# A change to a kernel

A Trainium2 kernel in raw Bass. Each change is traced through the code before it is run; then its result is given, and at the end why.

## The inputs

From the reference program:

~~~python
kernel_name = 'mk_flamingo_gated_d2_seqx_r4_91c05a'
~~~

The reference program's inputs, by name, type and shape:

~~~text
x: float32 [16, 256, 256]
ctx_1024: float32 [16, 256, 256]
g_xattn: float32 [2]
g_ffn: float32 [2]
L0_xattn_W_q: float32 [256, 1024]
L0_xattn_W_k: float32 [256, 64]
L0_xattn_W_v: float32 [256, 64]
L0_xattn_W_o: float32 [1024, 256]
L0_ffn_U1: float32 [256, 64]
L0_ffn_V1: float32 [64, 1024]
L0_ffn_b1: float32 [1024]
L0_ffn_U2: float32 [1024, 64]
L0_ffn_V2: float32 [64, 256]
L0_ffn_b2: float32 [256]
L1_xattn_Wq: float32 [256, 256]
L1_xattn_bq: float32 [256]
L1_xattn_Wk: float32 [256, 256]
L1_xattn_bk: float32 [256]
L1_xattn_Wv: float32 [256, 256]
L1_xattn_bv: float32 [256]
L1_ffn_w_gate: float32 [1024, 256]
L1_ffn_w_up: float32 [1024, 256]
L1_ffn_w_down: float32 [256, 1024]
~~~

## The kernel

This version passes the check below. Parts that the changes do not touch are left out, as marked.

~~~python
from contextlib import ExitStack
import concourse.bass as bass
from concourse import mybir
F32 = mybir.dt.float32
F32R = mybir.dt.float32r
BF16 = mybir.dt.bfloat16
ALU = mybir.AluOpType
ACT = mybir.ActivationFunctionType
AXX = mybir.AxisListType.X
P = 128
LN_EPS = 1e-5
CLIP = 1e-5
# ... lines 13 to 15 left out
def nth(n):
    return n + CREDIT
def flamingo(nc, x, ctx, g_xattn, g_ffn, Wq0, Wk0, Wv0, Wo0, U1, V1, b1, U2, V2, b2,
             Wq1, bq1, Wk1, bk1, Wv1, bv1, Wg, Wu, Wd, out):
    NB, SEQ, D = x.shape
    DK = Wk0.shape[1]
    PAIRS = Wq0.shape[1] // (2 * DK)
    FF = V1.shape[1]
    TB = SEQ // P
    KD = D // P
    KF = FF // P
    NT = NB * TB
    assert (SEQ, D, DK, PAIRS) == (256, 256, 64, 8) and NB % 2 == 0
    with ExitStack() as whole:
        def sb(name, shape, dt=F32, scope=whole):
            return scope.enter_context(nc.sbuf_tensor(name, shape, dt))
        def sem(name):
            return whole.enter_context(nc.semaphore(name))
        bank = [whole.enter_context(nc.psum_tensor(f"bank{i}", [P, 512], F32)) for i in range(8)]
        x_all = sb("x_all", [P, NT, D])
        ident = sb("ident", [P, P])
# ... lines 37 to 40 left out
        pool_goes, dve_goes, sp_goes = sem("pool_goes"), sem("dve_goes"), sem("sp_goes")
        def counted(name):
            s = sem(name)
            credits.append(s)
            return s
        R = U1.shape[1]
        w_high, w_low = sem("w_high"), sem("w_low")
        wo_low = sem("wo_low")
        raw = sb("raw", [P, 3, KF * D])
        WkvR = sb("WkvR", [P, KD, 2 * DK])
        U1H, U1L = (sb(n, [P, KD, 2 * R], F32R) for n in ("U1H", "U1L"))
        V1H, V1L = (sb(n, [P, FF], F32R) for n in ("V1H", "V1L"))
        V2H, V2L = (sb(n, [P, D], F32R) for n in ("V2H", "V2L"))
# ... lines 54 to 61 stand in the diff
        w2_in = [sem(f"w2_in{i}") for i in range(4)]
# ... lines 63 to 68 stand in the diff
        part = sb("part", [P, 3])
        def magnitudes(act, i, unused):
            act.wait_ge(w4_in[i], 16)
            act.activation(unused[:, :], raw[:, i, :], ACT.Abs, accum_out=part[:, i:i + 1]).then_inc(t_part, 1)
# ... lines 73 to 75 left out
        fxn = sb("fxn", [P, CT, D])
# ... lines 77 to 88 left out
        def chunk_root(pool, c):
            pool.wait_ge(n_stats, nth(c + 1))
            pool.sem_inc(pool_goes, 1)
            pool.tensor_scalar(fve[:, :], fmv[:, :, 1], LN_EPS, 1.0, ALU.add, ALU.mult).then_inc(n_eps, 1)
            pool.wait_ge(n_eps, nth(c + 1))
            pool.tensor_tensor(frs[:, :], fve[:, :], half[:, 0:CT], ALU.pow).then_inc(n_rstd, 1)
        def chunk_normalise(dve, c):
            dve.wait_ge(n_rstd, nth(c + 1))
            dve.wait_ge(f_xT, nth(c))
            for t in range(CT):
                i = dve.tensor_scalar(fxn[:, t, :], x_all[:, c * CT + t, :], fmv[:, t, 0:1], frs[:, t:t + 1],
                                      ALU.subtract, ALU.mult)
            i.then_inc(n_xn, 1)
        ctx3 = sb("ctx3", [P, 2, TB, D])
        mxc, mxn = sb("mxc", [P, TB, D]), sb("mxn", [P, TB, D])
# ... lines 104 to 108 left out
        def batch_stats(dve, b):
            dve.wait_ge(m_xn, nth(b))
# ... lines 111 to 116 left out
        def batch_normalise(pool, b):
# ... lines 118 to 120 left out
            pool.tensor_scalar(mve[:, :], mmv[:, :, 1], LN_EPS, 1.0, ALU.add, ALU.mult).then_inc(m_eps, 1)
            pool.wait_ge(m_eps, nth(b + 1))
            pool.tensor_tensor(mrs[:, :], mve[:, :], half[:, 0:TB], ALU.pow).then_inc(m_rstd, 1)
            pool.tensor_tensor(mxc[:, :, :], x_b, mmv[:, :, 0:1].to_broadcast([P, TB, D]), ALU.subtract).then_inc(m_xc, 1)
# ... lines 125 to 130 stand in the diff
            pool.tensor_tensor(x_b, x_b, gbv[:, :].unsqueeze(1).to_broadcast([P, TB, D]),
                               ALU.add).then_inc(m_bias, 1)
        p1 = ExitStack()
        WqH, WqL = (sb(n, [P, KD, 2 * DK * PAIRS], F32R, p1) for n in ("WqH", "WqL"))
        WoH, WoL = (sb(n, [P, PAIRS, D], F32R, p1) for n in ("WoH", "WoL"))
# ... lines 136 to 139 left out
        V2R = sb("V2R", [P, D], F32, p1)
        def flat(w):
            return w[:, :, :].rearrange("p a b -> p (a b)")
        splits = [(flat(WkvR), flat(WkvH), flat(WkvL), w_in[0], 32),
                  (raw[:, 0, :], flat(WqH), flat(WqL), w_in[1], 16),
                  (raw[:, 1, :], flat(WoH), flat(WoL), w_in[2], 16),
# ... lines 146 to 152 stand in the diff
            act.wait_ge(landed, n)
            act.activation(high, src, ACT.Copy).then_inc(w_high, 1)
        def low_part(eng, i):
            src, high, low, landed, n = splits[i]
            eng.wait_ge(w_high, i + 1)
            eng.tensor_tensor(low, src, high.bitcast(F32), ALU.subtract).then_inc(wo_low if i == WO else w_low, 1)
        x_in = [sem("x_in0"), sem("x_in1")]
        ctx_in = [sem("ctx_in0"), sem("ctx_in1")]
        stats_done, var_eps, rstd_done, xc_done, xn_done = (counted(n) for n in (
            "stats_done", "var_eps", "rstd_done", "xc_done", "xn_done"))
        xT_mm, xT_high, xT_low = counted("xT_mm"), counted("xT_high"), counted("xT_low")
        cT_mm, cT_high, cT_low = counted("cT_mm"), counted("cT_high"), counted("cT_low")
        kv_mm, kv_high, kv_low, v_mm, v_done = (counted(n) for n in ("kv_mm", "kv_high", "kv_low", "v_mm", "v_done"))
        q_mm, q_high, q_low = counted("q_mm"), counted("q_high"), counted("q_low")
        s_mm, max_done, exp_done, inv_done, norm_done = (counted(n) for n in (
            "s_mm", "max_done", "exp_done", "inv_done", "norm_done"))
        pT_mm, pT_even, pT_odd = counted("pT_mm"), counted("pT_even"), counted("pT_odd")
        pv_mm, o_high, o_low = counted("pv_mm"), counted("o_high"), counted("o_low")
        wo_mm, x_done = counted("wo_mm"), counted("x_done")
        first_credits = list(credits)
        credits.clear()
        n_stats, n_eps, n_rstd, n_xn, n_bias = (counted(n) for n in ("n_stats", "n_eps", "n_rstd", "n_xn", "n_bias"))
        f_xT, f_xTH, f_xTL = counted("f_xT"), counted("f_xTH"), counted("f_xTL")
        f_p, f_pH, f_pL = counted("f_p"), counted("f_pH"), counted("f_pL")
        f_h, f_gelu, f_q, f_qH, f_qL = (counted(n) for n in ("f_h", "f_gelu", "f_q", "f_qH", "f_qL"))
        f_v, f_res = counted("f_v"), counted("f_res")
# ... lines 179 to 185 stand in the diff
        t_ones, t_part, t_total, t_mean, t_quant, t_clip, t_turn, t_act, t_dve, t_rnd = (sem(n) for n in (
            "t_ones", "t_part", "t_total", "t_mean", "t_quant", "t_clip", "t_turn", "t_act", "t_dve", "t_rnd"))
        z_stats, z_eps, z_rstd, z_xn, z_max, z_dq, z_qa, z_qb = (counted(n) for n in (
            "z_stats", "z_eps", "z_rstd", "z_xn", "z_max", "z_dq", "z_qa", "z_qb"))
        z_dq0, z_deq, z_h2, z_nm, z_rd = (counted(n) for n in ("z_dq0", "z_deq", "z_h2", "z_nm", "z_rd"))
        z_zd = counted("z_zd")
        z_xT, z_xTs, z_g, z_u, z_silu, z_h, z_hmax, z_hdq = (counted(n) for n in (
            "z_xT", "z_xTs", "z_g", "z_u", "z_silu", "z_h", "z_hmax", "z_hdq"))
        z_ha, z_hb, z_hT, z_hTs, z_d, z_res = (counted(n) for n in ("z_ha", "z_hb", "z_hT", "z_hTs", "z_d", "z_res"))
# ... lines 195 to 197 left out
        ctx_sb = sb("ctx_sb", [P, 2, TB, D], F32, p1)
        xc, xn = sb("xc", [P, TB, D], F32, p1), sb("xn", [P, TB, D], F32, p1)
# ... lines 200 to 203 left out
        xTH, xTL = (sb(n, [P, 2, KD, SEQ], F32R, p1) for n in ("xTH", "xTL"))
        cTH, cTL = (sb(n, [P, KD, SEQ], F32R, p1) for n in ("cTH", "cTL"))
        kH, kL = (sb(n, [P, 2, SEQ], F32R, p1) for n in ("kH", "kL"))
        vT_sb = sb("vT_sb", [P, SEQ], F32, p1)
        v_sb = sb("v_sb", [P, 2, TB * DK], F32, p1)
        q_st = sb("q_st", [P, 2, 2, SEQ], F32R, p1)
# ... lines 210 to 234 left out
        with nc.Block() as block:
            @block.sync
            def _(sp):
# ... lines 238 to 258 left out
                for i, w in enumerate((Wq1, Wk1, Wv1)):
                    sp.dma_start(w3R[i][:, :, :], wq_view(w)).then_inc(w3_in[i], 16)
                sp.dma_start(bqT[:, :], bq1.rearrange("(j p) -> p j", p=P), allow_slow_non_contiguous=True).then_inc(w3_in[3], 16)
                sp.dma_start(bkT[:, :], bk1.rearrange("(j p) -> p j", p=P), allow_slow_non_contiguous=True).then_inc(w3_in[3], 16)
                sp.dma_start(gbv[:, :], bv1.partition_broadcast(P)).then_inc(w3_in[3], 16)
# ... lines 264 to 266 left out
                sp.wait_ge(w_low, WQ + 1)
# ... lines 268 to 271 left out
                sp.wait_ge(w3_in[3], 48)
            @block.gpsimd
            def _(pool):
                def root(b):
                    pool.wait_ge(stats_done, nth(b + 1))
                    pool.sem_inc(pool_goes, 1)
                    pool.tensor_scalar(vare[:, :], meanvar[:, :, 1], LN_EPS, 1.0, ALU.add, ALU.mult).then_inc(var_eps, 1)
                    pool.wait_ge(var_eps, nth(b + 1))
                    pool.tensor_tensor(rstd[:, :], vare[:, :], half[:, 0:TB], ALU.pow).then_inc(rstd_done, 1)
                def layernorm(b):
# ... lines 282 to 284 left out
                    pool.tensor_tensor(xc[:, :, :], x_all[:, bass.ds(b * TB, TB), :],
                                       meanvar[:, :, 0:1].to_broadcast([P, TB, D]), ALU.subtract).then_inc(xc_done, 1)
                    pool.wait_ge(xc_done, nth(b + 1))
                    pool.tensor_tensor(xn[:, :, :], xc[:, :, :], rstd[:, :].unsqueeze(2).to_broadcast([P, TB, D]),
                                       ALU.mult).then_inc(xn_done, 1)
                def normalise(b0, p, h):
# ... lines 291 to 294 left out
                    pool.tensor_scalar(probs[:, r, P:BLK], probs[:, r, P:BLK], rowinv[:, r, 1:2], 1.0,
                                       ALU.mult, ALU.mult).then_inc(norm_done, 1)
# ... lines 297 to 305 left out
                pool.memset(ident[:, :], 0.0).then_inc(const_done, 1)
# ... lines 307 to 318 left out
                pool.tensor_copy(ident16[:, :], ident[:, :]).then_inc(const_bf16, 1)
# ... lines 320 to 327 left out
                pool.wait_ge(w3_in[3], 48)
                pool.tensor_scalar(gbv[:, :], gbv[:, :], gates[:, 1:2], 1.0, ALU.mult, ALU.mult).then_inc(biases_scaled, 1)
            @block.scalar
            def _(act):
                def xT(b, par):
                    act.wait_ge(xT_mm, nth(b + 1))
                    act.activation(xTH[:, par, :, :], prep_bank[:, :].rearrange("p (k n) -> p k n", k=KD), ACT.Copy).then_inc(xT_high, 1)
                def cT(b):
                    act.wait_ge(cT_mm, nth(b + 1))
                    act.activation(cTH[:, :, :], prep_bank[:, :].rearrange("p (k n) -> p k n", k=KD), ACT.Copy).then_inc(cT_high, 1)
                def kv(b, par):
# ... lines 339 to 342 left out
                    act.activation(vT_sb[DK:P, :], prep_bank[DK:P, 0:SEQ], ACT.Copy).then_inc(kv_high, 1)
                def v(b, par):
                    act.wait_ge(v_mm, nth(b + 1))
                    act.activation(v_sb[:, par, :], prep_bank[:, SEQ:SEQ + TB * DK], ACT.Copy).then_inc(v_done, 1)
                def q(b0, p):
                    act.wait_ge(q_mm, nth(b0 * PAIRS + p + 1))
                    for h in range(2):
                        rows = slice(h * DK, h * DK + DK)
                        act.activation(q_st[rows, p % 2, h, :], q_bank[rows, 0:SEQ], ACT.Copy,
                                       scale=DK ** -0.5).then_inc(q_high, 1)
                def exp(b0, p, h):
# ... lines 354 to 356 left out
                    act.activation(probs[:, r, 0:P], probs[:, r, 0:P], ACT.Exp, bias=negmax[:, r, 0:1], scale=-1.0,
                                   accum_out=rowsum[:, r, 0:1])
                    act.activation(probs[:, r, P:BLK], probs[:, r, P:BLK], ACT.Exp, bias=negmax[:, r, 1:2], scale=-1.0,
                                   accum_out=rowsum[:, r, 1:2]).then_inc(exp_done, 1)
                def pT(b0, p):
                    act.wait_ge(pT_mm, nth((b0 * PAIRS + p) * 2 + 2))
                    act.activation(probsT[:, p % 2, 1, :], pT_bank[1][:, 0:BLK], ACT.Copy).then_inc(pT_odd, 1)
                def o(b0, p):
                    act.wait_ge(pv_mm, nth(b0 * PAIRS + p + 1))
                    act.activation(oH[:, p % 2, :], o_bank[:, 0:SEQ], ACT.Copy).then_inc(o_high, 1)
# ... lines 367 to 403 left out
            def _(dve):
                def stats(b, par):
                    dve.wait_ge(x_in[par], 16 * (b // 2 + 1) if isinstance(b, int) else (b - par) * 8 + 16)
# ... lines 407 to 413 left out
                def low(sem_high, n, dst, src, high, sem_low):
                    dve.wait_ge(sem_high, nth(n))
                    dve.tensor_tensor(dst, src, high.bitcast(F32), ALU.subtract).then_inc(sem_low, 1)
# ... lines 417 to 422 left out
                def kv(b, par):
                    dve.wait_ge(kv_high, nth(b + 1))
                    for h in range(2):
                        rows = slice(h * DK, h * DK + DK)
                        i = dve.tensor_tensor(kL[rows, par, :], prep_bank[0:DK, 0:SEQ], kH[0:DK, par, :].bitcast(F32), ALU.subtract)
                    i.then_inc(kv_low, 1)
                def q(b0, p):
                    for h in range(2):
                        rows, other = slice(h * DK, h * DK + DK), slice((1 - h) * DK, (1 - h) * DK + DK)
                        dve.wait_ge(q_high, nth((b0 * PAIRS + p) * 2 + h + 1))
                        dve.scalar_tensor_tensor(out=q_st[other, p % 2, h, :], in0=q_bank[rows, 0:SEQ], scalar=DK ** -0.5,
                                                 in1=q_st[rows, p % 2, h, :].bitcast(F32), op0=ALU.mult,
                                                 op1=ALU.subtract).then_inc(q_low, 1)
                def rowmax(b0, p, h):
# ... lines 437 to 443 left out
                    dve.tensor_tensor_reduce(probs[:, r, P:BLK], s_bank[h][:, SEQ:2 * SEQ], mask[:, :], -1.0, -MASKED * 10,
                                             ALU.add, ALU.min, negmax[:, r, 1:2]).then_inc(max_done, 1)
# ... lines 446 to 454 left out
                def residual(b):
                    dve.wait_ge(wo_mm, nth((b + 1) * PAIRS))
                    dve.scalar_tensor_tensor(out=x_all[:, bass.ds(b * TB, TB), :].rearrange("p t d -> p (t d)"),
                                             in0=wo_bank[:, :], scalar=gates[:, 0:1],
                                             in1=x_all[:, bass.ds(b * TB, TB), :].rearrange("p t d -> p (t d)"),
                                             op0=ALU.mult, op1=ALU.add).then_inc(x_done, 1)
# ... lines 461 to 503 left out
            def _(pe):
# ... lines 505 to 514 left out
                def cT(b, par):
                    pe.wait_ge(ctx_in[par], 16 * (b // 2 + 1) if isinstance(b, int) else (b - par) * 8 + 16)
# ... lines 517 to 595 left out
                def step(b0, r):
# ... lines 597 to 609 left out
                    if there(b0, r):
                        if isinstance(b0, int) and b0 * PAIRS + r == 0:
# ... lines 612 to 624 left out
                pe.wait_ge(w_low, WKV + 1)
                kv(0)
                v(0)
                pe.wait_ge(w_low, WQ + 1)
                loop(pe, step)
        p1.close()
        ternary = [sb(n, [P, KF * D], BF16) for n in ("wgQ", "wuQ", "wdQ")]
        wmean = sb("wmean", [P, 3])
        wscale = sb("wscale", [P, 3])
        dmean = sb("dmean", [P, 1])
        ones = sb("ones", [P, P])
        p2 = ExitStack()
        fxH, fxL = (sb(n, [P, KD, CH], F32R, p2) for n in ("fxH", "fxL"))
# ... lines 638 to 643 stand in the diff
                step(0, k)
            with eng.Fori(0, (NC - 4) // 2) as it:
                for k in range(1, 3):
                    step(it * 2, k)
            for k in range(1, 5):
                step(NC - 4, k)
        def inside(c0, k, n):
            return not isinstance(c0, int) or 0 <= c0 + k < n
        def done_before(c0, k):
            return isinstance(c0, int) and c0 + k == 0
        with nc.Block() as block:
# ... lines 655 to 659 left out
            def _(pool):
                def step(c0, k):
                    if inside(c0, k + 2, NC) and not done_before(c0, k + 2):
                        chunk_root(pool, c0 + k + 2)
                    if inside(c0, k + 1, NC):
                        c = c0 + k + 1
                        pool.wait_ge(n_xn, nth(c + 1))
                        pool.tensor_tensor(tiles(c), tiles(c), gb2[:, :].unsqueeze(1).to_broadcast([P, CT, D]),
                                           ALU.add).then_inc(n_bias, 1)
                    if isinstance(c0, int) and c0 > 0 and k <= 3:
                        i = k - 1
                        pool.wait_ge(t_mean, 3)
                        pool.tensor_scalar(raw[:, i, :], raw[:, i, :], wscale[:, i:i + 1], ROUND, ALU.mult, ALU.add).then_inc(t_quant, 1)
                        pool.wait_ge(t_quant, 2 * i + 1)
                        pool.tensor_scalar(ternary[i][:, :], raw[:, i, :], -ROUND, 1.0, ALU.add, ALU.mult).then_inc(t_quant, 1)
# ... lines 675 to 678 left out
            def _(dve):
                def step(c0, k):
                    if inside(c0, k - 1, NC):
                        c = c0 + k - 1
                        dve.wait_ge(f_qH, nth(c + 1))
                        dve.tensor_tensor(fqL[:, :], qq_bank[:, :], fqH[:, :].bitcast(F32), ALU.subtract).then_inc(f_qL, 1)
                    if inside(c0, k + 1, NC) and not done_before(c0, k + 1):
                        chunk_normalise(dve, c0 + k + 1)
                    if inside(c0, k - 1, NC):
                        c = c0 + k - 1
                        dve.wait_ge(n_bias, nth(c + 1))
                        for j in range(2):
                            dve.wait_ge(f_v, nth(2 * c + j + 1))
                            dve.scalar_tensor_tensor(out=tiles(c, 2 * j, 2).rearrange("p t d -> p (t d)"), in0=y_bank[j][:, :],
                                                     scalar=gates[:, 2:3], in1=tiles(c, 2 * j, 2).rearrange("p t d -> p (t d)"),
                                                     op0=ALU.mult, op1=ALU.add).then_inc(f_res, 1)
                    if inside(c0, k + 2, NC) and not done_before(c0, k + 2):
                        chunk_stats(dve, c0 + k + 2)
                    if inside(c0, k + 1, NC):
                        c = c0 + k + 1
                        for j in range(KD):
                            dve.wait_ge(f_xTH, nth(KD * c + j + 1))
                            dve.tensor_tensor(fxL[:, j, :], x_bank[j][:, :], fxH[:, j, :].bitcast(F32), ALU.subtract).then_inc(f_xTL, 1)
# ... lines 702 to 708 stand in the diff
                        dve.reciprocal(wscale[:, :], wmean[:, :]).then_inc(t_mean, 1)
                        dve.tensor_scalar(dmean[:, :], wmean[:, 2:3], gates[:, 3:4], None, ALU.mult).then_inc(t_mean, 1)
                    if isinstance(c0, int) and c0 + k == NC - 1:
# ... lines 712 to 714 left out
            def _(act):
                def gelu(c, f):
                    act.wait_ge(f_h, nth(KF * c + f + 1))
                    act.activation(fh[:, f % 4, :], h_bank[f % 2][:, :], ACT.Gelu_apprx_tanh, bias=b1T[:, f:f + 1]).then_inc(f_gelu, 1)
                def step(c0, k):
                    if inside(c0, k - 1, NC):
                        act.wait_ge(f_q, nth(c0 + k))
                        act.activation(fqH[:, :], qq_bank[:, :], ACT.Copy).then_inc(f_qH, 1)
                    for f in range(KF):
                        if inside(c0, k, NC):
                            gelu(c0 + k, f)
                        if f == 3 and inside(c0, k + 1, NC):
# ... lines 727 to 737 stand in the diff
            def _(pe):
                def turn(c):
                    pe.wait_ge(n_xn, nth(c + 1))
                    pe.wait_ge(f_xTL, nth(KD * c))
                    for j in range(KD):
                        for t in range(CT):
                            i = pe.transpose(x_bank[j][:, t * P:(t + 1) * P], fxn[:, t, j * P:(j + 1) * P], ident[:, :])
# ... lines 745 to 759 left out
                    pe.matmul(h_bank[f % 2][:, :], V1H[:, cols], fps[:, par, :], start=True, stop=False)
                    pe.matmul(h_bank[f % 2][:, :], V1L[:, cols], fps[:, par, :], start=False, stop=True).then_inc(f_h, 1)
                def down2(c, f):
# ... lines 763 to 768 stand in the diff
                    if f == KF - 2:
                        i.then_inc(f_q, 1)
                def up2(c):
                    pe.wait_ge(f_qL, nth(c + 1))
                    for j in range(2):
                        pe.wait_ge(f_res, nth(2 * (c - 1) + j + 1))
                        for t in range(2):
                            cols = slice((2 * j + t) * P, (2 * j + t + 1) * P)
                            n = 0
                            for a, w in ((fqH, V2H), (fqH, V2L), (fqL, V2H)):
# ... lines 779 to 784 stand in the diff
                            up1(c0 + k, k % 2, f)
                            if f % 2 and f >= 3:
                                down2(c0 + k, f - 3)
# ... lines 788 to 798 stand in the diff
                        pe.wait_ge(t_ones, 1)
                        pe.wait_ge(t_part, 3)
                        pe.matmul(y_bank[1][:, 0:3], ones[:, :], part[:, :], start=True, stop=True).then_inc(t_total, 1)
                loop2(pe, step)
        p2.close()
# ... lines 804 to 810 stand in the diff
        asum = sb("asum", [P, TB], F32, p3)
# ... lines 812 to 818 stand in the diff
            with eng.Fori(0, (NB - 4) // 4) as it:
                for k in range(4):
                    step(it * 4, k)
            for k in range(4):
                step(NB - 4, k)
        def halves(t):
            return t[:, :].rearrange("p (k n) -> p k n", k=2)
        with nc.Block() as block:
# ... lines 827 to 834 left out
            def _(pool):
                def step(b0, k):
                    if inside(b0, k + 3, NB) and not done_before(b0, k + 3):
                        batch_normalise(pool, b0 + k + 3)
                    if isinstance(b0, int) and b0 > 0 and k >= 1:
# ... lines 840 to 843 left out
            def _(act):
                def step(b0, k):
                    b, par = b0 + k, k % 2
                    if inside(b0, k + 2, NB):
                        act.wait_ge(a_xT, nth(b + 3))
                        act.activation(axH[:, par, :, :], halves(xT_b), ACT.Copy).then_inc(a_xTH, 1)
# ... lines 850 to 874 stand in the diff
                def low(dst, src, high, done):
                    dve.tensor_tensor(dst, src, high.bitcast(F32), ALU.subtract).then_inc(done, 1)
                def low_biased(n, sem_high, dst, src, bias, high, done):
                    for m in range(KD):
                        dve.wait_ge(sem_high, nth(n + KD))
                        dve.scalar_tensor_tensor(out=dst[:, m, :], in0=src[:, m * SEQ:(m + 1) * SEQ], scalar=bias[:, m:m + 1],
                                                 in1=high[:, m, :].bitcast(F32), op0=ALU.add, op1=ALU.subtract).then_inc(done, 1)
                def step(b0, k):
                    b, par = b0 + k, k % 2
                    if inside(b0, k + 3, NB) and not done_before(b0, k + 3):
                        batch_stats(dve, b + 3)
                    if inside(b0, k + 2, NB):
                        dve.wait_ge(a_xTH, nth(b + 3))
# ... lines 888 to 899 stand in the diff
                        for t in range(TB):
                            dve.scalar_tensor_tensor(out=x_all[:, b * TB + t, :], in0=o_b[:, t * D:(t + 1) * D], scalar=ainv[:, t:t + 1],
# ... lines 902 to 910 stand in the diff
                        dve.wait_ge(a_inv, nth(2 * (b + 1) + 1))
                        dve.tensor_scalar(ainv[:, :], ainv[:, :], gates[:, 1:2], None, ALU.mult).then_inc(a_inv, 1)
                        dve.wait_ge(a_inv, nth(2 * (b + 2)))
                loop3(dve, step)
            @block.tensor
            def _(pe):
                def turn(dst, src):
                    for j in range(KD):
                        for t in range(TB):
                            i = pe.transpose(dst[:, j * SEQ + t * P:j * SEQ + (t + 1) * P], src[:, t, j * P:(j + 1) * P], ident[:, :])
                    return i
                def rows(dst, w, aH, aL, done):
                    for m in range(KD):
                        n = 0
                        for j in range(KD):
                            for wp, a in ((w[0], aH), (w[1], aH), (w[0], aL)):
                                i = pe.matmul(dst[:, m * SEQ:(m + 1) * SEQ], wp[:, j, m * P:(m + 1) * P], a[:, j, :],
                                              start=(n == 0), stop=(n == 3 * KD - 1))
                                n += 1
                    i.then_inc(done, 1)
                def by_token(dst, aH, aL, wH, wL, done):
                    for t in range(TB):
                        n = 0
                        for j in range(KD):
                            for a, w in ((aH, wH), (aH, wL), (aL, wH)):
                                i = pe.matmul(dst[:, t * SEQ:(t + 1) * SEQ], a[:, j, t * P:(t + 1) * P], w[:, j, :],
                                              start=(n == 0), stop=(n == 3 * KD - 1))
                                n += 1
                    i.then_inc(done, 1)
                def step(b0, k):
                    b, par = b0 + k, k % 2
                    nxt = 1 - par
                    if inside(b0, k + 2, NB):
                        pe.wait_ge(m_xn, nth(b + 3))
                        pe.wait_ge(a_xTL, nth(b + 2))
                        turn(xT_b, mxn).then_inc(a_xT, 1)
                        pe.wait_ge(c_in[par], 16 * ((b + 2) // 2 + 1) if isinstance(b, int) else (b0 + 2 + k - par) * 8 + 16)
# ... lines 948 to 958 stand in the diff
                        for j in range(TB):
                            for t in range(TB):
# ... lines 961 to 971 stand in the diff
                        pe.wait_ge(a_res, nth(TB * b))
                        for t in range(TB):
                            for j in range(TB):
                                i = pe.matmul(o_b[:, t * D:(t + 1) * D], apT[:, j, t * P:(t + 1) * P], av[:, j, :],
# ... lines 976 to 985 stand in the diff
        WgT, WuT = (sb(n, [P, KD, FF], BF16, p4) for n in ("WgT", "WuT"))
        WdT = sb("WdT", [P, KF, D], BF16, p4)
        rnd = sb("rnd", [P, 1], F32, p4)
# ... lines 989 to 996 left out
        zxn = sb("zxn", [P, 2, D], F32, p4)
        zxq = sb("zxq", [P, D], BF16, p4)
        zxT = sb("zxT", [P, KD, P], BF16, p4)
        zg, zh = sb("zg", [P, FF], F32, p4), sb("zh", [P, 2, FF], F32, p4)
        zd = sb("zd", [P, 2, D], F32, p4)
# ... lines 1002 to 1004 left out
        stored = [sem("stored0"), sem("stored1")]
        xq_bank, hT_bank, d_bank = bank[0], bank[5], bank[6:8]
# ... lines 1007 to 1016 left out
        with nc.Block() as block:
            @block.gpsimd
            def _(pool):
                def step(i0, k):
                    i = i0 + k
                    if inside(i0, k + 4, NT):
# ... lines 1023 to 1025 left out
                        pool.tensor_scalar(zve[:, :], zmv[:, 1:2], LN_EPS, 1.0, ALU.add, ALU.mult).then_inc(z_eps, 1)
# ... lines 1027 to 1030 left out
                        pool.tensor_scalar(znm[:, par:par + 1], zmv[:, 0:1], zrs[:, par:par + 1], -1.0, ALU.mult, ALU.mult).then_inc(z_nm, 1)
                    if inside(i0, k, NT):
# ... lines 1033 to 1035 left out
                        pool.tensor_scalar(zhq[:, k % 2, :], zh[:, k % 2, :], -ROUND, 1.0, ALU.add, ALU.mult).then_inc(z_hb, 1)
                        pool.wait_ge(z_res, nth(i - 3))
                        pool.sem_inc(pool_goes, 1)
                        pool.tensor_scalar(zrd[:, k % 4:k % 4 + 1], zhdq[:, :], dmean[:, 0:1], 1.0, ALU.mult, ALU.mult).then_inc(z_rd, 1)
                    if inside(i0, k - 2, NT):
                        pool.wait_ge(z_zd, nth(i - 1))
                        pool.sem_inc(pool_goes, 1)
                        pool.tensor_tensor(x_all[:, i - 2, :], x_all[:, i - 2, :], zd[:, k % 2, :], ALU.add).then_inc(z_res, 1)
                    if inside(i0, k + 3, NT):
# ... lines 1045 to 1047 left out
                        pool.tensor_scalar(zxn[:, par, :], zxn[:, par, :], zsc[:, 0:1], ROUND, ALU.mult, ALU.add).then_inc(z_qa, 1)
                        pool.wait_ge(z_h2, nth(2 * (n - 2)))
                        pool.sem_inc(pool_goes, 1)
                        pool.tensor_scalar(zdeq[:, par, :], wmean[:, 0:2], zdq[:, 0:1], 1.0, ALU.mult, ALU.mult).then_inc(z_deq, 1)
# ... lines 1052 to 1054 left out
                        pool.tensor_scalar(zxq[:, :], zxn[:, par, :], -ROUND, 1.0, ALU.add, ALU.mult).then_inc(z_qb, 1)
# ... lines 1056 to 1058 left out
            def _(act):
                def half_weight(w):
                    act.wait_ge(t_turn, 2 * w + 1)
                    act.activation(flat(turned[w])[:, 0:HALF], bank[1 + 2 * w][:, :].bitcast(BF16), ACT.Copy).then_inc(t_act, 1)
                def step(i0, k):
# ... lines 1064 to 1069 left out
                    if inside(i0, k + 1, NT):
                        for n in range(2):
# ... lines 1072 to 1074 left out
                            act.activation(zg[:, n * 512:(n + 1) * 512], bank[1 + n][:, :], ACT.Silu, scale=zdeq[:, (k + 1) % 2, 0:1]).then_inc(z_silu, 1)
                    if inside(i0, k, NT):
                        act.wait_ge(z_hdq, nth(i + 1))
                        act.activation(zh[:, k % 2, :], zh[:, k % 2, :], ACT.Identity, scale=zhsc[:, 0:1], bias=rnd[:, 0:1]).then_inc(z_ha, 1)
# ... lines 1079 to 1084 left out
                    if inside(i0, k + 3, NT):
# ... lines 1086 to 1088 left out
                        act.activation(zxn[:, par, :], x_all[:, i + 3, :], ACT.Identity, scale=zrs[:, par:par + 1],
                                       bias=znm[:, par:par + 1]).then_inc(z_xn, 1)
                    if inside(i0, k - 1, NT):
                        act.wait_ge(z_hT, nth(i))
                        act.wait_ge(z_d, nth(i - 1))
                        act.activation(zhT[:, :, :], hT_bank[:, :].bitcast(BF16).rearrange("p (k n) -> p k n", k=KF), ACT.Copy).then_inc(z_hTs, 1)
# ... lines 1095 to 1098 left out
            def _(dve):
                def step(i0, k):
# ... lines 1101 to 1108 left out
                    if isinstance(i0, int) and i == -4:
                        for w in range(3):
                            dve.wait_ge(t_turn, 2 * w + 2)
                            dve.tensor_copy(flat(turned[w])[:, HALF:2 * HALF], bank[2 + 2 * w][:, :].bitcast(BF16)).then_inc(t_dve, 1)
                    if one:
                        for n in range(2):
# ... lines 1115 to 1117 left out
                            dve.scalar_tensor_tensor(out=zh[:, (k + 1) % 2, n * 512:(n + 1) * 512], in0=bank[3 + n][:, :],
                                                     scalar=zdeq[:, (k + 1) % 2, 1:2], in1=zg[:, n * 512:(n + 1) * 512],
                                                     op0=ALU.mult, op1=ALU.mult).then_inc(z_h2, 1)
# ... lines 1121 to 1123 left out
                    if one:
                        dve.wait_ge(z_h2, nth(2 * (i + 2)))
                        dve.tensor_reduce(zhmax[:, :], zh[:, (k + 1) % 2, :], AXX, ALU.max, apply_absolute_value=True).then_inc(z_h, 1)
                    if three:
                        dve.wait_ge(z_xn, nth(i + 4))
                        dve.tensor_reduce(zamax[:, :], zxn[:, (k + 3) % 2, :], AXX, ALU.max, apply_absolute_value=True).then_inc(z_max, 1)
                    if one:
                        dve.wait_ge(z_h, nth(i + 2))
                        dve.wait_ge(z_rd, nth(i + 1))
                        dve.tensor_scalar(zhdq[:, :], zhmax[:, :], CLIP, 1.0 / QMAX, ALU.max, ALU.mult).then_inc(z_hmax, 1)
                    if three:
                        dve.wait_ge(z_max, nth(i + 4))
                        dve.wait_ge(z_deq, nth(i + 3))
                        dve.tensor_scalar(zdq[:, :], zamax[:, :], CLIP, 1.0 / QMAX, ALU.max, ALU.mult).then_inc(z_dq0, 1)
# ... lines 1138 to 1147 left out
            def _(pe):
                def wide(first, w, done, free, n_free):
                    for n in range(2):
# ... lines 1151 to 1154 left out
                        m.then_inc(done, 1)
# ... lines 1156 to 1183 left out
                for i in range(3):
                    for half_ in range(2):
                        for n in range(KF):
                            at = half_ * KF + n
                            rows, cols = (at % KF, at // KF) if i < 2 else (at % KD, at // KD)
# ... lines 1189 to 1229 left out
~~~

## The check

Each version is built for the chip and then run in the instruction-level simulator with its race detector on. The run must end, and the outputs must be finite and agree with the reference within bounds. A version can fail by a data race, a semaphore race, a deadlock, NaN or inf, wrong values, a read of memory that it has not written, or a refusal by the build. The simulator fills memory that was never written with NaN and refuses most reads of bytes that still belong to an earlier tile.

## Change 1, to the kernel above

~~~diff
--- before.py
+++ after.py
@@ -54,8 +54,11 @@
         U2s = sb("U2s", [P, KF, R])
         b1T = sb("b1T", [P, KF])
         gb2 = sb("gb2", [P, D])
-        w3 = [tuple(sb(n + part, [P, KD, D], F32R) for part in "HL") for n in ("wq3", "wk3", "wv3")]
+        wqkH, wqkL = (sb(n, [P, KD, D], F32R) for n in ("wqkH", "wqkL"))
+        wv3H, wv3L = (sb(n, [P, KD, D], F32R) for n in ("wv3H", "wv3L"))
         bqT, bkT = sb("bqT", [P, KD]), sb("bkT", [P, KD])
+        keyT = sb("keyT", [P, KD])
+        rowW, rowC = sb("rowW", [P, D]), sb("rowC", [P, 1])
         gbv = sb("gbv", [P, D])
         w3R = [sb(n, [P, KD, D]) for n in ("wq3R", "wk3R", "wv3R")]
         w_in = [sem(f"w_in{i}") for i in range(3)]
@@ -63,6 +66,8 @@
         w3_in = [sem(f"w3_in{i}") for i in range(4)]
         w4_in = [sem(f"w4_in{i}") for i in range(3)]
         biases_scaled = sem("biases_scaled")
+        u_T, u_qT, u_kT, u_mm, u_vec, u_high, u_low, u_vecs = (sem(n) for n in (
+            "u_T", "u_qT", "u_kT", "u_mm", "u_vec", "u_high", "u_low", "u_vecs"))
         const_done, const_bf16 = sem("const_done"), sem("const_bf16")
         CONSTS = 5
         gates_in, gates_done = sem("gates_in"), sem("gates_done")
@@ -125,6 +130,7 @@
             pool.wait_ge(m_rstd, nth(b + 1))
             pool.wait_ge(m_xc, nth(b + 1))
             pool.wait_ge(a_xT, nth(b))
+            pool.wait_ge(a_u, nth(TB * b))
             pool.sem_inc(pool_goes, 1)
             pool.tensor_tensor(mxn[:, :, :], mxc[:, :, :], mrs[:, :].unsqueeze(2).to_broadcast([P, TB, D]),
                                ALU.mult).then_inc(m_xn, 1)
@@ -146,7 +152,7 @@
                   (flat(U1R), flat(U1H), flat(U1L), w2_in[0], 32),
                   (V1R[:, :], V1H[:, :], V1L[:, :], w2_in[1], 32),
                   (V2R[:, :], V2H[:, :], V2L[:, :], w2_in[2], 32)] + [
-                  (flat(w3R[i]), flat(w3[i][0]), flat(w3[i][1]), w3_in[i], 16) for i in range(3)]
+                  (flat(w3R[2]), flat(wv3H), flat(wv3L), w3_in[2], 16)]
         WKV, WQ, WO, SECOND, THIRD = 0, 1, 2, 3, 6
         def high_part(act, i):
             src, high, low, landed, n = splits[i]
@@ -179,7 +185,7 @@
         m_stats, m_eps, m_rstd, m_xc, m_xn, m_bias = (counted(n) for n in (
             "m_stats", "m_eps", "m_rstd", "m_xc", "m_xn", "m_bias"))
         a_xT, a_xTH, a_xTL, a_cT, a_cTH, a_cTL = (counted(n) for n in ("a_xT", "a_xTH", "a_xTL", "a_cT", "a_cTH", "a_cTL"))
-        a_k, a_kH, a_kL, a_q, a_qH, a_qL, a_v, a_vb = (counted(n) for n in ("a_k", "a_kH", "a_kL", "a_q", "a_qH", "a_qL", "a_v", "a_vb"))
+        a_q, a_qH, a_qL, a_v, a_vb, a_u = (counted(n) for n in ("a_q", "a_qH", "a_qL", "a_v", "a_vb", "a_u"))
         a_s, a_max, a_bias, a_exp, a_inv, a_pT, a_pTs, a_o, a_res = (counted(n) for n in (
             "a_s", "a_max", "a_bias", "a_exp", "a_inv", "a_pT", "a_pTs", "a_o", "a_res"))
         c_in = [sem("c_in0"), sem("c_in1")]
@@ -638,6 +644,8 @@
         fps = sb("fps", [P, 2, CH], F32R, p2)
         fh = sb("fh", [P, 4, CH], F32, p2)
         fqH, fqL = (sb(n, [P, CH], F32R, p2) for n in ("fqH", "fqL"))
+        wqT, wkT = (sb(n, [P, KD, D], F32, p2) for n in ("wqT", "wkT"))
+        bkB = sb("bkB", [P, KD, P], F32, p2)
         x_bank, p_bank, h_bank, qq_bank, y_bank = bank[0:2], bank[2], bank[3:5], bank[5], bank[6:8]
         def loop2(eng, step):
             for k in range(-2, 1):
@@ -702,7 +710,20 @@
                         dve.wait_ge(f_pH, nth(c + 1))
                         dve.tensor_tensor(fps[R:2 * R, (k + 1) % 2, :], p_bank[R:2 * R, :], fps[R:2 * R, (k + 1) % 2, :].bitcast(F32),
                                           ALU.subtract).then_inc(f_pL, 1)
+                    if isinstance(c0, int) and c0 + k == -1:
+                        dve.wait_ge(u_T, 2)
+                        dve.tensor_copy(flat(wkT), y_bank[1][:, :]).then_inc(u_kT, 1)
+                        for j in range(KD):
+                            i = dve.tensor_copy(bkB[:, j, :], bkT[:, j:j + 1].to_broadcast([P, P]))
+                        i.then_inc(u_kT, 1)
                     if isinstance(c0, int) and c0 + k == 0:
+                        dve.wait_ge(u_high, 1)
+                        dve.tensor_tensor(flat(wqkL), qq_bank[:, :], flat(wqkH).bitcast(F32), ALU.subtract).then_inc(u_low, 1)
+                        dve.wait_ge(u_vec, 1)
+                        dve.tensor_copy(rowW[:, :], y_bank[0][:, 0:D])
+                        dve.tensor_copy(keyT[:, :], y_bank[0][:, D:D + KD])
+                        dve.tensor_copy(rowC[:, :], y_bank[0][:, D + KD:D + KD + 1]).then_inc(u_vecs, 1)
+                        low_part(dve, THIRD)
                         dve.wait_ge(t_total, 1)
                         dve.tensor_scalar(wmean[:, :], y_bank[1][:, 0:3], 1.0 / (D * FF), CLIP, ALU.mult, ALU.max).then_inc(t_mean, 1)
                         dve.wait_ge(t_mean, 1)
@@ -727,11 +748,17 @@
                             for j in range(KD):
                                 act.wait_ge(f_xT, nth(c0 + k + 2))
                                 act.activation(fxH[:, j, :], x_bank[j][:, :], ACT.Copy).then_inc(f_xTH, 1)
+                    if isinstance(c0, int) and c0 + k == -1:
+                        act.wait_ge(u_T, 1)
+                        act.activation(flat(wqT), y_bank[0][:, :], ACT.Copy).then_inc(u_qT, 1)
                     if inside(c0, k + 1, NC):
                         act.wait_ge(f_p, nth(c0 + k + 2))
                         act.activation(fps[:, (k + 1) % 2, :], p_bank[:, :], ACT.Copy).then_inc(f_pH, 1)
                     if isinstance(c0, int) and c0 + k == -1:
                         magnitudes(act, 2, ternary[2])
+                        act.wait_ge(u_mm, 1)
+                        act.activation(flat(wqkH), qq_bank[:, :], ACT.Copy).then_inc(u_high, 1)
+                        high_part(act, THIRD)
                 magnitudes(act, 1, ternary[1])
                 loop2(act, step)
             @block.tensor
@@ -763,6 +790,8 @@
                     pe.wait_ge(f_gelu, nth(KF * c + f + 2))
                     if f == 0:
                         pe.wait_ge(f_qL, nth(c))
+                        if isinstance(c, int) and c == 0:
+                            pe.wait_ge(u_low, 1)
                     for g in (f, f + 1):
                         rows = slice((g % 2) * R, (g % 2) * R + R)
                         i = pe.matmul(qq_bank[rows, :], U2s[:, g, :], fh[:, g % 4, :], start=(g < 2), stop=(g >= KF - 2))
@@ -779,6 +808,32 @@
                                 i = pe.matmul(y_bank[j][:, t * D:(t + 1) * D], a[:, cols], w[:, :], start=(n == 0), stop=(n == 2))
                                 n += 1
                         i.then_inc(f_v, 1)
+                def turn_weights():
+                    for w, done in ((0, w3_in[0]), (1, w3_in[1])):
+                        pe.wait_ge(done, 16)
+                        for j in range(KD):
+                            for m in range(KD):
+                                i = pe.transpose(y_bank[w][:, j * D + m * P:j * D + (m + 1) * P],
+                                                 w3R[w][:, m, j * P:(j + 1) * P], ident[:, :])
+                        i.then_inc(u_T, 1)
+                def fold_weights():
+                    pe.wait_ge(u_qT, 1)
+                    pe.wait_ge(u_kT, 2)
+                    for m in range(KD):
+                        for j in range(KD):
+                            i = pe.matmul(qq_bank[:, m * D:(m + 1) * D], wqT[:, j, m * P:(m + 1) * P], wkT[:, j, :],
+                                          start=(j == 0), stop=(j == KD - 1))
+                    i.then_inc(u_mm, 1)
+                    for j in range(KD):
+                        pe.matmul(y_bank[0][:, 0:D], bkB[:, j, :], wqT[:, j, :], start=(j == 0), stop=(j == KD - 1))
+                    for m in range(KD):
+                        for j in range(KD):
+                            pe.matmul(y_bank[0][:, D + m:D + m + 1], wkT[:, j, m * P:(m + 1) * P], bqT[:, j:j + 1],
+                                      start=(j == 0), stop=(j == KD - 1))
+                    for j in range(KD):
+                        i = pe.matmul(y_bank[0][:, D + KD:D + KD + 1], bkB[:, j, :], bqT[:, j:j + 1],
+                                      start=(j == 0), stop=(j == KD - 1))
+                    i.then_inc(u_vec, 1)
                 def step(c0, k):
                     for f in range(KF):
                         if inside(c0, k, NC):
@@ -788,11 +843,16 @@
                         if f == 1 and inside(c0, k - 1, NC):
                             if isinstance(c0, int) and c0 + k == 1:
                                 pe.wait_ge(t_mean, 1)
+                                pe.wait_ge(u_vecs, 1)
                             up2(c0 + k - 1)
                         if f == 2 and inside(c0, k + 1, NC):
                             turn(c0 + k + 1)
+                            if isinstance(c0, int) and c0 + k == -1:
+                                turn_weights()
                         if f == 7 and inside(c0, k + 1, NC):
                             down1(c0 + k + 1)
+                            if isinstance(c0, int) and c0 + k == -1:
+                                fold_weights()
                     if inside(c0, k, NC):
                         down2(c0 + k, KF - 2)
                     if isinstance(c0, int) and c0 + k == 0:
@@ -804,7 +864,10 @@
         p3 = ExitStack()
         SCALE = float(D) ** -0.5
         axH, axL, acH, acL = (sb(n, [P, 2, KD, SEQ], F32R, p3) for n in ("axH", "axL", "acH", "acL"))
-        akH, akL, aqH, aqL = (sb(n, [P, KD, SEQ], F32R, p3) for n in ("akH", "akL", "aqH", "aqL"))
+        aqH, aqL = (sb(n, [P, KD, SEQ], F32R, p3) for n in ("aqH", "aqL"))
+        au = sb("au", [P, 2, TB], F32, p3)
+        anm = sb("anm", [P, TB], F32, p3)
+        adot = sb("adot", [P, D], F32, p3)
         av = sb("av", [P, TB, D], F32, p3)
         aneg = sb("aneg", [P, TB], F32, p3)
         abias = sb("abias", [P, TB], F32, p3)
@@ -812,7 +875,8 @@
         ainv = sb("ainv", [P, TB], F32, p3)
         ap_ = sb("ap", [P, TB, SEQ], F32, p3)
         apT = sb("apT", [P, TB, SEQ], F32, p3)
-        xT_b, cT_b, k_b, q_b, v_b, s_b, pT_b, o_b = bank
+        xT_b, cT_b, q_b, v_b, pT_b, o_b = bank[0:6]
+        s_bank3 = bank[6:8]
         def loop3(eng, step):
             for k in range(-3, 0):
                 step(0, k)
@@ -850,25 +914,20 @@
                         act.wait_ge(a_cT, nth(b + 3))
                         act.activation(acH[:, par, :, :], halves(cT_b), ACT.Copy).then_inc(a_cTH, 1)
                     if inside(b0, k + 1, NB):
-                        act.wait_ge(a_k, nth(b + 2))
+                        act.wait_ge(a_q, nth(b + 2))
                         for m in range(KD):
-                            act.activation(akH[:, m, :], k_b[:, m * SEQ:(m + 1) * SEQ], ACT.Identity, bias=bkT[:, m:m + 1]).then_inc(a_kH, 1)
+                            act.activation(aqH[:, m, :], q_b[:, m * SEQ:(m + 1) * SEQ], ACT.Identity, bias=keyT[:, m:m + 1]).then_inc(a_qH, 1)
                     if inside(b0, k, NB):
                         act.wait_ge(a_pT, nth(b + 1))
                         act.activation(apT[:, :, :], halves(pT_b), ACT.Copy).then_inc(a_pTs, 1)
                     if inside(b0, k + 1, NB):
-                        act.wait_ge(a_q, nth(b + 2))
-                        for m in range(KD):
-                            act.activation(aqH[:, m, :], q_b[:, m * SEQ:(m + 1) * SEQ], ACT.Identity, bias=bqT[:, m:m + 1]).then_inc(a_qH, 1)
                         act.wait_ge(a_v, nth(b + 2))
                         act.wait_ge(a_o, nth(TB * (b + 1)))
                         act.activation(av[:, :, :], halves(v_b), ACT.Copy).then_inc(a_vb, 1)
-                        act.wait_ge(a_bias, nth(b + 2))
+                        act.wait_ge(a_bias, nth(2 * (b + 2)))
                         for t in range(TB):
-                            act.activation(ap_[:, t, :], s_b[:, t * SEQ:(t + 1) * SEQ], ACT.Exp, bias=abias[:, t:t + 1],
+                            act.activation(ap_[:, t, :], s_bank3[1 - par][:, t * SEQ:(t + 1) * SEQ], ACT.Exp, bias=abias[:, t:t + 1],
                                            scale=SCALE, accum_out=asum[:, t:t + 1]).then_inc(a_exp, 1)
-                for i in range(THIRD, len(splits)):
-                    high_part(act, i)
                 loop3(act, step)
             @block.vector
             def _(dve):
@@ -888,12 +947,12 @@
                         low(axL[:, par, :, :], halves(xT_b), axH[:, par, :, :], a_xTL)
                         dve.wait_ge(a_cTH, nth(b + 3))
                         low(acL[:, par, :, :], halves(cT_b), acH[:, par, :, :], a_cTL)
-                    if isinstance(b0, int) and b0 + k == -2:
-                        for i in range(THIRD, len(splits)):
-                            low_part(dve, i)
+                        dve.wait_ge(m_xn, nth(b + 3))
+                        for t in range(TB):
+                            dve.scalar_tensor_tensor(out=adot[:, :], in0=mxn[:, t, :], scalar=1.0, in1=rowW[:, :], op0=ALU.mult,
+                                                     op1=ALU.mult, accum_out=au[:, par, t:t + 1]).then_inc(a_u, 1)
                     if inside(b0, k + 1, NB):
-                        low_biased(KD * (b + 1), a_kH, akL, k_b, bkT, akH, a_kL)
-                        low_biased(KD * (b + 1), a_qH, aqL, q_b, bqT, aqH, a_qL)
+                        low_biased(KD * (b + 1), a_qH, aqL, q_b, keyT, aqH, a_qL)
                     if inside(b0, k, NB):
                         dve.wait_ge(m_bias, nth(b + 1))
                         dve.wait_ge(a_o, nth(TB * (b + 1)))
@@ -902,9 +961,15 @@
                                                      in1=x_all[:, b * TB + t, :], op0=ALU.mult, op1=ALU.add).then_inc(a_res, 1)
                     if inside(b0, k + 1, NB):
                         dve.wait_ge(a_s, nth(b + 2))
-                        dve.tensor_reduce(aneg[:, :], halves(s_b), AXX, ALU.max, negate=True).then_inc(a_max, 1)
-                        dve.wait_ge(a_max, nth(b + 2))
-                        dve.tensor_scalar(abias[:, :], aneg[:, :], SCALE, None, ALU.mult).then_inc(a_bias, 1)
+                        dve.tensor_reduce(aneg[:, :], halves(s_bank3[1 - par]), AXX, ALU.max, negate=True).then_inc(a_max, 1)
+                        dve.wait_ge(a_u, nth(TB * (b + 2)))
+                        dve.tensor_scalar(au[:, 1 - par, :], au[:, 1 - par, :], rowC[:, 0:1], None, ALU.add).then_inc(a_max, 1)
+                        dve.wait_ge(a_max, nth(3 * (b + 1) + 2))
+                        dve.tensor_tensor(anm[:, :], aneg[:, :], au[:, 1 - par, :], ALU.subtract).then_inc(a_max, 1)
+                        dve.wait_ge(a_max, nth(3 * (b + 2)))
+                        dve.tensor_tensor(abias[:, :], anm[:, :], au[:, 1 - par, :], ALU.add).then_inc(a_bias, 1)
+                        dve.wait_ge(a_bias, nth(2 * (b + 1) + 1))
+                        dve.tensor_scalar(abias[:, :], abias[:, :], SCALE, None, ALU.mult).then_inc(a_bias, 1)
                         dve.wait_ge(a_exp, nth(TB * (b + 2)))
                         dve.wait_ge(a_res, nth(TB * (b + 1)))
                         dve.reciprocal(ainv[:, :], asum[:, :]).then_inc(a_inv, 1)
@@ -948,11 +1013,9 @@
                         pe.wait_ge(a_cTL, nth(b + 2))
                         turn(cT_b, ctx3[:, par, :, :]).then_inc(a_cT, 1)
                     if inside(b0, k + 1, NB):
-                        pe.wait_ge(a_cTL, nth(b + 2))
-                        pe.wait_ge(a_kL, nth(KD * (b + 1)))
-                        if isinstance(b0, int) and b0 + k == -1:
-                            pe.wait_ge(w_low, len(splits) - 1)
-                        rows(k_b, w3[1], acH[:, nxt, :, :], acL[:, nxt, :, :], a_k)
+                        pe.wait_ge(a_xTL, nth(b + 2))
+                        pe.wait_ge(a_qL, nth(KD * (b + 1)))
+                        rows(q_b, (wqkH, wqkL), axH[:, nxt, :, :], axL[:, nxt, :, :], a_q)
                     if inside(b0, k, NB):
                         pe.wait_ge(a_exp, nth(TB * (b + 1)))
                         pe.wait_ge(a_pTs, nth(b))
@@ -961,11 +1024,11 @@
                                 i = pe.transpose(pT_b[:, j * SEQ + t * P:j * SEQ + (t + 1) * P], ap_[:, t, j * P:(j + 1) * P], ident[:, :])
                         i.then_inc(a_pT, 1)
                     if inside(b0, k + 1, NB):
-                        pe.wait_ge(a_xTL, nth(b + 2))
-                        pe.wait_ge(a_qL, nth(KD * (b + 1)))
-                        rows(q_b, w3[0], axH[:, nxt, :, :], axL[:, nxt, :, :], a_q)
+                        pe.wait_ge(a_cTL, nth(b + 2))
                         pe.wait_ge(a_vb, nth(b + 1))
-                        by_token(v_b, acH[:, nxt, :, :], acL[:, nxt, :, :], w3[2][0], w3[2][1], a_v)
+                        if isinstance(b0, int) and b0 + k == -1:
+                            pe.wait_ge(w_low, len(splits) - 1)
+                        by_token(v_b, acH[:, nxt, :, :], acL[:, nxt, :, :], wv3H, wv3L, a_v)
                     if inside(b0, k, NB):
                         pe.wait_ge(a_pTs, nth(b + 1))
                         pe.wait_ge(a_vb, nth(b + 1))
@@ -976,10 +1039,9 @@
                                               start=(j == 0), stop=(j == TB - 1))
                             i.then_inc(a_o, 1)
                     if inside(b0, k + 1, NB):
-                        pe.wait_ge(a_kL, nth(KD * (b + 2)))
                         pe.wait_ge(a_qL, nth(KD * (b + 2)))
-                        pe.wait_ge(a_exp, nth(TB * (b + 1)))
-                        by_token(s_b, aqH, aqL, akH, akL, a_s)
+                        pe.wait_ge(a_exp, nth(TB * b))
+                        by_token(s_bank3[nxt], aqH, aqL, acH[:, nxt, :, :], acL[:, nxt, :, :], a_s)
                 loop3(pe, step)
         p3.close()
         p4 = ExitStack()
~~~

### Trace

1. Hunks in order.
- Tiles: `w3` becomes `wqkH/L` and `wv3H/L`; `keyT`, `rowW`, `rowC` are new.
- Semaphores `u_T … u_vecs` are new.
- `batch_normalise` gains a wait on `a_u`.
- `splits` keeps one third-phase entry (index 6, `wv3`).
- `a_k*` semaphores leave, `a_u` arrives.
- Phase 2 tiles: `wqT`, `wkT`, `bkB`.
- Phase 2 DVE: a block at `c0 + k == -1` (`wkT`, `bkB`) and additions at `c0 + k == 0` (`wqkL`, `rowW`, `keyT`, `rowC`, `low_part`).
- Phase 2 ACT: `wqT` copy, `wqkH` copy, `high_part` at -1.
- Phase 2 PE: `u_low` wait in `down2`, `turn_weights`, `fold_weights`, `u_vecs` wait before `up2`; banks `y_bank`, `qq_bank`.
- Phase 3: tiles `au`, `anm`, `adot`; banks renamed, `s_bank3` is two banks; the k projection is gone; `q_b` uses `wqk`; scores use `acH/acL`.

2. Algebra. `turn_weights` puts the transpose of `w3R[w][:, m, j*P:(j+1)*P]` at column `j*D + m*P`, so `wqT[p, j, a]` is Wq[a, j*P+p]. In `fold_weights`, `qq_bank[:, m*D:(m+1)*D]` sums over `j` the product of `wqT[:, j, mP..]` transposed with `wkT[:, j, :]`: rows a in block m, columns b, equal to Wq·Wkᵀ. That is the layout `rows` wants from `wqkH[:, j, m*P:(m+1)*P]`. `y_bank[0]` receives Wq·bk on columns 0:256 broadcast over partitions, Wk·bq on 256 and 257, and bk·bq on 258. These match `rowW`, `keyT` and `rowC`. The values are right.

3. Do the successive `start=True` groups in `y_bank[0]` harm each other? The Trainium skill's PSUM page states that such a start clears bits over the bank, not data. Each group finishes before the next starts on PE, so no partial sum is lost. Closed.

4. Phase 2, trip k=-1. PE at f==2 runs `turn(0)`, then `turn_weights`, waiting on `w3_in[0]` and `w3_in[1]`, and posts `u_T` = 1, 2. ACT waits `u_T` 1, copies `wqT`, posts `u_qT` 1, then waits `f_p` for chunk 0. PE at f==7 runs `down1(0)` and only then `fold_weights`, so `f_p` comes before PE waits for `u_kT` 2. DVE passes `f_pH` for chunk 0, then waits `u_T` 2, copies `wkT` and the two `bkB` columns, and posts `u_kT` 1 and 2. PE passes, posts `u_mm` and `u_vec`. ACT waits `u_mm` 1, copies `wqkH`, posts `u_high` 1, then runs `high_part(act, 6)`. No cycle in this trip. `bkT` is covered by `sp.wait_ge(w3_in[3], 48)` at the end of the first block.

5. Trip k=0, the first with `down2`. PE step, per the printed lines, for each f: `up1(c0 + k, k % 2, f)`, then `if f % 2 and f >= 3: down2(c0 + k, f - 3)`. KF is 8, since two pieces of 512 make FF. At f=0, 1, 2, PE runs `up1(0, f)`, and at f==2 `turn(1)`. At f=3 it runs `up1(0, 3)` and then `down2(0, 0)`. There f == 0 and c == 0, so the new line `pe.wait_ge(u_low, 1)` applies. Question: who posts `u_low`, and can it be reached while PE stands here?

6. The only increment of `u_low` is in the DVE block under `c0 + k == 0`: `dve.tensor_tensor(flat(wqkL), qq_bank[:, :], ...).then_inc(u_low, 1)`. In the DVE step this stands after the `inside(c0, k + 1, NC)` section. For k=0 that section has c = 1; it first waits `f_xTH` for chunk 1, then `dve.wait_ge(f_pH, nth(c + 1))`, that is `nth(2)`.

7. Who posts the second `f_pH`? ACT at step 0, after all eight `gelu(0, f)` calls: `act.wait_ge(f_p, nth(c0 + k + 2))`, again `nth(2)`. ACT's `gelu(0, 4)` needs `f_h` at `nth(5)`, which comes from `up1(0, 4)`. PE issues that only after `down2(0, 0)`. Likewise `f_p` for chunk 1 comes from `down1(1)` at f == 7 of the same PE step.

8. Could the credits satisfy these waits early? `nth(n)` is `n + CREDIT`, and every `counted` semaphore is in the credits list, so each wait still demands n real increments. Only one `f_pH` (chunk 0) has been posted by then. The `u_*` names are plain `sem`, waited on by plain counts. Could PE go past its wait? The page on TensorE lets LDWEIGHTS be pulled ahead, while MATMULs stay in program order; nothing there passes a semaphore wait of its own stream. Could the section be skipped? `inside(0, 1, NC)` is true, since `loop2` uses NC - 4.

9. The cycle is closed: PE at `down2(0, 0)` waits for `u_low`; DVE waits for `f_pH` of chunk 1; ACT waits in `gelu(0, 4)` for `f_h`; `f_h` needs PE. `f_xTH` for chunk 1 does arrive (`turn(1)` at f==2, ACT after `gelu(0, 3)`), so DVE reaches exactly this stop. No schedule avoids it, as each engine's stream is fixed.

10. Remaining places. `down2(0, 0)` is guarded against the DVE read of `qq_bank`; `u_high` orders ACT's read first. `up2(0)` waits `u_vecs`, protecting `y_bank[0]`. `low_part(dve, THIRD)` waits `w_high` 7, whose seven increments are all issued; `w_low` then reaches 6, equal to `len(splits) - 1`. In phase 3 `s_bank3[nxt]` for batch b+1 was last read by exp of batch b-1, which `a_exp` at `nth(TB * b)` covers. `au[:, par, t]` is written for b+2 after the in-order DVE uses of batch b, with `a_u` ordering its later readers. `a_max` counts three a batch, `a_bias` two, consistent with 3(b+2) and 2(b+2). The tile growth is a few KiB and the full total cannot be formed.

11. Forecast: no earlier fault was found, and the wait cycle of steps 5 to 9 is certain at the first chunk of phase 2. The run should stall with PE, ACT and DVE waiting on one another.

Verdict before the run: it deadlocks (chance of passing: 3 in 100).

### Result

The version deadlocked.

~~~text
DeadlockException: Deadlock detected!
simulate(): machine quiescent with 54 timeline(s) still parked — deadlock:
  core 0 I-4124: parked on SemWait { wait: SyncWait { sync_type: semaphore, id: 169, ant_name: Some("n_stats"), wait_mode: sem_ge_reg, wait_value: None, wait_reg: Some("Pool_tmp_4121") }, receive_overhead_ns: 8 }
  core 0 I-4240: parked on SemWait { wait: SyncWait { sync_type: semaphore, id: 178, ant_name: Some("f_pH"), wait_mode: sem_ge_imm, wait_value: Some(66), wait_reg: None }, receive_overhead_ns: 7 }
  core 0 I-4588: parked on SemWait { wait: SyncWait { sync_type: semaphore, id: 180, ant_name: Some("f_h"), wait_mode: sem_ge_imm, wait_value: Some(69), wait_reg: None }, receive_overhead_ns: 8 }
[cut]
~~~

## Trying a fix

Steps 5 to 9 found this fault: with a credit of 64, `f_pH` 66 is DVE's `nth(2)` and `f_h` 69 is ACT's `nth(5)`; PE's wait on `u_low` is likely in the cut part. The post of `u_low` must precede DVE's wait for chunk 1, so it belongs in trip -1.

~~~diff
--- before.py
+++ after.py
@@ -717,7 +717,7 @@
                             i = dve.tensor_copy(bkB[:, j, :], bkT[:, j:j + 1].to_broadcast([P, P]))
                         i.then_inc(u_kT, 1)
-                    if isinstance(c0, int) and c0 + k == 0:
                         dve.wait_ge(u_high, 1)
                         dve.tensor_tensor(flat(wqkL), qq_bank[:, :], flat(wqkH).bitcast(F32), ALU.subtract).then_inc(u_low, 1)
+                    if isinstance(c0, int) and c0 + k == 0:
                         dve.wait_ge(u_vec, 1)
                         dve.tensor_copy(rowW[:, :], y_bank[0][:, 0:D])
~~~

In trip -1 DVE posts both `u_kT` before it waits for `u_high`. PE then folds and posts `u_mm`, and ACT copies `wqkH`; neither needs a later DVE instruction, so `u_low` arrives before `down2(0, 0)`. The `u_vecs` copies stay in trip 0, ahead of `up2(0)` in trip 1. No count or tile changes. The risk is a fault in phase 3 or the space total that the stall hid, and it looks modest. Chance of passing: 82 in 100.

The patched version failed with a data race.

~~~text
RaceCondition: Single-core race (core 0)
WRITE(adot) without proper synchronization with prior op WRITE(adot) which is DVE instruction #1979, but this WRITE is only synchronized with DVE instructions through #1974.
Prior Instruction I-5712 : DVE TensorScalarPtr wait:S[m_xn]>=65 out=[dt.float32@adot_set:[[256, 128], [1, 256]], dt.float32@au_set:[[4, 128], [1, 1]]] in=[dt.float32@mxn_set:[[512, 128], [1, 256]], 1, dt.float32@rowW_set:[[256, 128], [1, 256]]] op0=AluOpType.mult reverse0=False op1=AluOpType.mult reverse1=False apply_transpose=False is_tensor_scalar_addr=False is_scalar_tensor_tensor=True is_tensor_tensor_scan=False negate_second_output=False  update:S[a_u]++1
[cut]
~~~

### A second try, on top of the first

The deadlock is gone, and a race in phase 3 that it hid now shows. Both writes are to `adot`: I-5712, DVE instruction 1979, waits `m_xn` 65, that is `nth(1)`, so it is `t` = 0 of batch 0. The rest is cut; the later write is likely `t` = 1. Both turns of the loop over `TB` write the whole of `adot[:, :]`, and nothing stands between them, so DVE is synchronized only through 1974. Across batches `m_xn` does order them, because Pool waits for `a_u` at `nth(TB * b)` before it writes `mxn`. The shared scratch tile of the change set this off. A repair can wait for the previous write; counting `a_u` does so without a larger tile. The other printed new tiles rewritten on DVE, `aneg`, `anm`, `abias` and `au`, already have such waits.

~~~diff
--- before.py
+++ after.py
@@ -950,4 +950,5 @@
                         dve.wait_ge(m_xn, nth(b + 3))
                         for t in range(TB):
+                            dve.wait_ge(a_u, nth(TB * (b + 2) + t))
                             dve.scalar_tensor_tensor(out=adot[:, :], in0=mxn[:, t, :], scalar=1.0, in1=rowW[:, :], op0=ALU.mult,
                                                      op1=ALU.mult, accum_out=au[:, par, t:t + 1]).then_inc(a_u, 1)
~~~

Before turn `t` of batch b + 2, exactly `TB * (b + 2) + t` increments of `a_u` have been issued, all by DVE itself, so the wait always ends and covers the last write of `adot`. No tile grows and no other engine is asked for anything. The remaining risks are a further unordered pair in phase 3 or 4 and the numerical bounds. The waits on `a_max`, `a_bias` and `a_exp` appear to order the rest. Chance of passing: 85 in 100.

The patched version passed the check.

The run confirms both cures: `u_low` now precedes DVE's wait for chunk 1, and `adot` is rewritten in order. It was not run on a chip. DVE now waits for the folding in trip -1, and each turn over `TB` waits for the one before; the wait at `t` = 0 repeats what `m_xn` gives. As far as the printed lines show, the second patch only orders writes that nothing reads, so it satisfies the check without changing a result. A slot of `adot` per `t` would serve too. "printed new tiles" is false of `aneg` and `abias`, which are older. The first try also counts the space total among what the stall hid; the build comes before the simulator run, so it had already accepted the tiles.

## Why change 1 failed

The rule comes from the code: each engine's stream stops at an unmet wait, so a post must not stand behind a wait that needs the stopped engine's later work. Before the change `down2` had no wait on `u_low`, and nothing in phase 2 wrote the folded product into `qq_bank`. The Trainium skill's page on debugging hangs lists unsatisfiable waits as a cause, so a chip would stall too.

The second rule comes from the race message: two writes of the same bytes need synchronization even when DVE issues both, and issue order alone does not count. The tile `adot` did not exist before the change. The printed lines never read it; they use only the `accum_out` in `au`, so no wrong value on a chip is shown to follow from that pair.

The trace in hindsight. Steps 5 to 9 decided the deadlock, and the run of the first try, which got past phase 2's waits, bears them out. Step 4's freedom from a cycle at k = -1 held as well, also with the `u_low` post moved into that trip.

The credit in step 8 rested on left-out lines; the results support it.

Step 10 did not examine `adot[:, :]`, which successive DVE instructions write with no wait between them. For `au` it leans on "in-order DVE uses", which is not enough by itself; its conclusion holds because DVE waits on `a_max` and `a_bias` after those uses. The deadlock hid this second fault. The patched version kept the change's counts for `a_u`, `a_max` and `a_bias`, and its pass supports what step 10 says of `s_bank3`, `au` and the tile growth.

To carry over. When one engine gains a wait inside a software-pipelined step, follow the sole increment back through its own engine's earlier waits and check that none needs work the waiting engine issues later. Then check every scratch output that a loop rewrites, even one that nothing reads.
